# A change to a kernel

A Trainium2 kernel in raw Bass. Each change is traced through the code before it is run; then its result is given, and at the end why.

## The inputs

From the reference program:

~~~python
kernel_name = 'mk_recurrent_d2_jaxref_r8_ea5fa5'
~~~

The reference program's inputs, by name, type and shape:

~~~text
L0_attn_x: float32 [2, 512, 512]
L0_ffn_gate_w: float32 [512, 8]
L0_ffn_up_w: float32 [512, 1024]
L0_ffn_down_w: float32 [1024, 512]
L0_ffn_fc1_w: float32 [512, 256]
L0_ffn_fc2_w: float32 [256, 512]
L0_ffn_expert_w: float32 [256, 256]
L0_ffn_ln_gamma: float32 [512]
L0_ffn_ln_beta: float32 [512]
L1_attn_norm_w: float32 [512]
L1_attn_in_proj_w: float32 [18560, 512]
L1_attn_conv_w: float32 [10240, 4]
L1_attn_conv_b: float32 [10240]
L1_attn_dt_bias: float32 [128]
L1_attn_A_log: float32 [128]
L1_attn_Dp: float32 [128]
L1_attn_gnorm_w: float32 [8192]
L1_attn_out_proj_w: float32 [512, 8192]
L1_ffn_gate_q: int32 [1792, 512]
L1_ffn_gate_s: float32 [1792, 4]
L1_ffn_up_q: int32 [1792, 512]
L1_ffn_up_s: float32 [1792, 4]
L1_ffn_down_q: int32 [512, 1792]
L1_ffn_down_s: float32 [512, 14]
~~~

## The kernel

This version passes the check below. Parts that the changes do not touch are left out, as marked.

~~~python
from contextlib import ExitStack
import concourse.bass as bass
from concourse import mybir
F32 = mybir.dt.float32
U32 = mybir.dt.uint32
I32 = mybir.dt.int32
F32R = mybir.dt.float32r
ALU = mybir.AluOpType
ACT = mybir.ActivationFunctionType
P = 128
T = 1024
NT = T // P
D = 512
KD = D // P
NB = 2
SEQ = T // NB
TB = SEQ // P
# ... lines 18 to 24 left out
HEADS = 128
HP = 64
GROUPS = 8
NST = 128
HG = HEADS // GROUPS
CG = HG * HP
KC = CG // P
# ... lines 32 to 34 left out
KI = INT // P
# ... lines 36 to 38 left out
class Sems:
    def __init__(self, nc, ctx):
        self.nc, self.ctx = nc, ctx
    def __call__(self, name):
        return self.ctx.enter_context(self.nc.semaphore(name))
# ... lines 44 to 51 left out
    nc.tensor.matmul(dst, l_hi, r_hi, start=start, stop=False)
    nc.tensor.matmul(dst, l_hi, r_lo, start=False, stop=False)
    return nc.tensor.matmul(dst, l_lo, r_hi, start=False, stop=stop)
def layer0(nc, a, x1, x1_mv, ident, x1_dram, x1_stored, table):
    with ExitStack() as ctx:
        sem = Sems(nc, ctx)
        def sb(name, shape, dt=F32):
            return ctx.enter_context(nc.sbuf_tensor(name, shape, dt))
# ... lines 60 to 74 left out
        hid = xn
# ... lines 76 to 95 left out
        at = sb("at", [P, NT, 8], U32)
# ... lines 97 to 146 left out
        def _(sp):
# ... lines 148 to 172 left out
        def _(pe):
# ... lines 174 to 256 left out
        def _(act):
# ... lines 258 to 269 left out
            for n in range(NB):
# ... lines 271 to 302 left out
                for t in range(TB + 2):
                    g = n * TB + t
                    if t < TB:
# ... lines 306 to 310 left out
                        nc.scalar.activation(routed[:, t % 2, :], ps_a[:, i % 4, :], ACT.Copy,
                                             scale=rsum[:, g:g + 1]).then_inc(act_took, 1)
# ... lines 313 to 319 left out
        def _(dve):
# ... lines 321 to 345 left out
            for n in range(NB):
# ... lines 347 to 361 left out
                for t in range(TB):
# ... lines 363 to 369 left out
                    for j in range(1, TOPK):
                        add = nc.vector.scalar_tensor_tensor(mixed[:, t, :], shifted[:, g % 2, j, :], wexp[:, g, j:j + 1],
# ... lines 372 to 408 left out
        def _(pool):
# ... lines 410 to 430 left out
def layer1_inputs(nc, a, xn, mv, x1_stored, ident, ones, h_hi, h_lo, group_dram, acs_dram, g_dram):
    with ExitStack() as ctx:
        sem = Sems(nc, ctx)
        def sb(name, shape, dt=F32):
            return ctx.enter_context(nc.sbuf_tensor(name, shape, dt))
# ... lines 436 to 469 left out
        ps = ctx.enter_context(nc.psum_tensor("m_ps", [P, 8, 512], F32))
# ... lines 471 to 530 left out
        def pe_down(pe, i):
            m, first = i % KI, 4 if i < KI else 0
# ... lines 533 to 544 left out
        def pe_turn(src, first):
            for t in range(NT):
                mm = nc.tensor.transpose(ps[:, first + t // 4, (t % 4) * P:(t % 4 + 1) * P],
                                         src[:, t * P:(t + 1) * P], ident[:])
            mm.then_inc(turned, 1)
# ... lines 550 to 566 left out
        def act_out(act, j):
# ... lines 568 to 570 left out
            bank = j + 4 if j < TB else j - TB
# ... lines 572 to 579 left out
        def act_decay(act, n):
            for t in range(n * TB, (n + 1) * TB):
                act.wait_ge(acs_ready, t + 1)
                last = acs[:, (t + 1) * P - 1:(t + 1) * P]
# ... lines 584 to 668 left out
        def _(sp):
# ... lines 670 to 705 left out
        def _(pe):
# ... lines 707 to 760 left out
        def _(act):
# ... lines 762 to 810 left out
        def _(dve):
# ... lines 812 to 821 left out
            nc.vector.tensor_scalar(meansq[:], meansq[:], EPS, None, ALU.add).then_inc(meansq_ready, 1)
# ... lines 823 to 836 left out
            for m in range(KI):
# ... lines 838 to 841 left out
                for n in range(NB):
                    dve.wait_ge(silu_ready[n], m + 1)
                    nc.vector.tensor_tensor(gated[:, 0, :] if n == 0 else inner1[:, m, :], gated[:, n, :],
                                            ps[:, 2 * n + 1, :], ALU.mult).then_inc(inner_ready[n], 1)
                    if n == 0:
                        dve_in_lo(dve, m)
                if m == 0:
                    for n in range(NB):
                        dve.wait_ge(dt_proj, n + 1)
                        nc.vector.tensor_scalar(v[:, n, :], ps[:, 4 + n, :], dtb[:, 0:1], None,
                                                ALU.add).then_inc(v_ready, 1)
# ... lines 853 to 864 left out
        def _(pool):
# ... lines 866 to 887 left out
            for i in range(KI, 2 * KI):
                rest_down(i)
# ... lines 890 to 910 stand in the diff
        def sb(name, shape, dt=F32):
            return ctx.enter_context(nc.sbuf_tensor(name, shape, dt))
        mask = sb("s_mask", [P, P])
        par = sb("s_par", [P, 2, 66])
        steps = sb("s_steps", [P, 2, 3, TB, HG])
        cdecay = sb("s_cdecay", [P, 2, 2, HG])
        skip4 = sb("s_skip4", [P, 2, KC])
        w_raw = sb("s_w_raw", [P, 2, 2 * KD * P])
        w_hi = sb("s_w_hi", [P, 2, 2 * KD * P], F32R)
        w_lo = sb("s_w_lo", [P, 2, 2 * KD * P], F32R)
        wo_raw = sb("s_wo_raw", [P, 2, D])
# ... lines 922 to 928 stand in the diff
        hid = sb("s_hid", [P, KC, SEQ])
        gate = sb("s_gate", [P, KC, SEQ])
        b_l = sb("s_b_l", [P, 2, TB - 1, NST])
        cbt = sb("s_cbt", [P, 2, TB, P])
        hdt = sb("s_hdt", [P, 2, TB, P])
        hdd = sb("s_hdd", [P, 2, TB - 1, P])
        state = sb("s_state", [P, 2, TB - 1, P])
# ... lines 936 to 943 stand in the diff
        ssq = sb("s_ssq", [P, SEQ])
        meansq = sb("s_meansq", [P, TB])
        rms = sb("s_rms", [P, TB])
        rrms = sb("s_rrms", [P, TB])
        ps = ctx.enter_context(nc.psum_tensor("s_ps", [P, BANKS, 512], F32))
        ps_o = ctx.enter_context(nc.psum_tensor("s_ps_o", [P, TB, 512], F32))
        mask_loaded = sem("s_mask_loaded")
        par_loaded = [sem(f"s_par_loaded{b}") for b in range(2)]
        w_loaded = [sem(f"s_w_loaded{b}") for b in range(2)]
# ... lines 953 to 959 stand in the diff
        op_took = sem("s_op_took")
        w_hi_ready = sem("s_w_hi_ready")
# ... lines 962 to 964 left out
        skip_ready = sem("s_skip_ready")
        tap_ready = sem("s_tap_ready")
        conv_chain = sem("s_conv_chain")
        th_ready = sem("s_th_ready")
        tile_ready = sem("s_tile_ready")
        tg_ready = sem("s_tg_ready")
        state_chain = sem("s_state_chain")
        diff_ready = sem("s_diff_ready")
# ... lines 973 to 979 stand in the diff
        sq_ready = sem("s_sq_ready")
        ssq_ready = sem("s_ssq_ready")
        rms_ready = sem("s_rms_ready")
        rrms_ready = sem("s_rrms_ready")
        back = [sem(f"s_back{n}") for n in range(NB)]
# ... lines 985 to 987 left out
        class Unit:
# ... lines 989 to 991 left out
            def ahead(self, n):
                if n == 1:
                    return Unit(self.g + self.b, 1 - self.b, first=not self.scans)
                return self if n == 0 else Unit(self.g - 1 + self.b, 1 - self.b)
            def at(self, per, i):
                return self.u * per + i + 1
# ... lines 998 to 1019 stand in the diff
            return [c for c in range(NLOAD) if LOADS[c] == ("HG", k) or k == BC_SLOT and LOADS[c][0] == "BC"]
        def loads_at_start(k):
            return loads_of(k) if k == 0 else [LOADS.index(("HG", k))] if k == BC_SLOT else []
        def loads_ahead(k):
            return [c for c in loads_of(k + 1) if c not in loads_at_start(k + 1)] if k + 1 < KC else []
        def conv_tile(v, i):
            j = CONVS[i]
            return bT[:, v.b, :] if j == 0 else cT[:, v.b, :] if j == 1 else hid[:, j - 2, :]
        def channel_tile_before(un, k):
# ... lines 1029 to 1039 stand in the diff
            else:
                sp.wait_ge(out_ready, TB)
# ... lines 1042 to 1056 stand in the diff
                sp.wait_ge(out_ready, t + 1)
                sp.dma_start(out[:, t, :], acc[:, t, :]).then_inc(out_stored, 16)
        def sp_params(sp, v, wait):
            if wait is not None:
                sp.wait_ge(y_hi_ready, wait)
                sp.wait_ge(y_lo_ready, wait)
# ... lines 1063 to 1065 left out
            sp.dma_start(steps[:, v.b].rearrange("p s t h -> p s (t h)"),
                         src[:, :, v.b * TB * HG:(v.b + 1) * TB * HG]).then_inc(par_loaded[v.b], 16)
# ... lines 1068 to 1071 left out
        def sp_load(sp, v, c, free=True):
            slot, _ = load_slot(v, c)
# ... lines 1074 to 1077 left out
        def sp_rows(sp, v, k, free=True):
            for h in (2 * k, 2 * k + 1):
                if free:
                    sp.wait_ge(diff_ready, v.u * HG + h - 3)
                    sp.wait_ge(scale_ready, v.u * HG + h - 3)
                sp.dma_start(rows[:, h % 4, :], acs_dram[bass.ds(v.g * HG + h, 1), v.b * SEQ:(v.b + 1) * SEQ]
                             .to_broadcast((P, SEQ))).then_inc(rows_loaded[h % 4], 16)
        def sp_unit(sp, un):
# ... lines 1086 to 1088 left out
            for k in range(KC):
# ... lines 1090 to 1094 left out
                job = ("T", *divmod(k + 2, KC))
# ... lines 1096 to 1109 left out
        def pe_project(pe, v, c, half, dst, kind):
            slot, _ = load_slot(v, c)
            pe.wait_ge(w_hi_ready, v.at(NLOAD, c))
            pe.wait_ge(w_lo_ready, v.at(NLOAD, c))
            cols = slice(v.b * SEQ, (v.b + 1) * SEQ)
            for k in range(KD):
                at = slice((half * KD + k) * P, (half * KD + k + 1) * P)
                mm = three_passes(nc, dst, w_hi[:, slot, at], w_lo[:, slot, at], h_hi[:, k, cols], h_lo[:, k, cols],
# ... lines 1118 to 1124 stand in the diff
            mm.then_inc(done["CB"], 1)
        def pe_bt(pe, v, dst):
            for i in range(TB - 1):
                c = slice(i * P, (i + 1) * P)
                mm = nc.tensor.transpose(dst[:, c], bT[:, v.b, c], ident[:])
            mm.then_inc(done["BT"], 1)
        def pe_turn(pe, v, k, dst):
            pe.wait_ge(tile_ready, v.at(NCONV, CONVS.index(2 + k)))
            for i in range(TB):
                c = slice(i * P, (i + 1) * P)
                mm = nc.tensor.transpose(dst[:, c], hid[:, k, c], ident[:])
            mm.then_inc(done["T"], 1)
        def pe_state(pe, v, k, dst):
            pe.wait_ge(took["BT"], v.at(1, 0))
            pe.wait_ge(took["T"], v.at(KC, k))
            for i in range(TB - 1):
                mm = nc.tensor.matmul(dst[:, i * P:(i + 1) * P], b_l[:, v.b, i, :], hdd[:, k % 2, i, :],
                                      start=True, stop=True)
            mm.then_inc(done["ST"], 1)
        def pe_op(pe, v, k, tiles):
            if tiles[0] == 0:
                for s in (wo_hi_ready, wo_lo_ready, y_hi_ready, y_lo_ready):
                    pe.wait_ge(s, v.at(KC, k))
            for t in tiles:
                c = slice(t * P, (t + 1) * P)
                mm = three_passes(nc, ps_o[:, t, :], y_hi[:, k % 2, c], y_lo[:, k % 2, c], wo_hi[:, k % 2, :],
                                  wo_lo[:, k % 2, :], k == 0, k == KC - 1)
            if tiles[-1] == TB - 1:
                mm.then_inc(op_done, 1)
        def pe_ssq(pe, v, dst):
            pe.wait_ge(ssq_ready, v.at(KC - 1, KC - 2))
# ... lines 1156 to 1213 stand in the diff
            if not (first and c < 2):
                act_done(act, v, c - 2)
            nc.scalar.activation(w_hi[:, slot, :], w_raw[:, slot, :], ACT.Copy).then_inc(w_hi_ready, 1)
# ... lines 1217 to 1223 stand in the diff
            for h in (2 * k, 2 * k + 1):
                act.wait_ge(rows_loaded[h % 4], 16 * (v.u * (HG // 4) + h // 4 + 1))
                for i in range(TB):
                    c = slice(i * P, (i + 1) * P)
                    ins = nc.scalar.activation(lm[:, h % 4, c], rows[:, h % 4, c], ACT.Relu,
                                               bias=steps[:, v.b, 2, i, h:h + 1], scale=-1.0)
                ins.then_inc(diff_ready, 1)
        def act_exps(act, v, k):
            for h in (2 * k, 2 * k + 1):
                act.wait_ge(diff_ready, v.at(HG, h))
                nc.scalar.activation(lm[:, h % 4, :], lm[:, h % 4, :], ACT.Exp, scale=-1.0).then_inc(exp_ready, 1)
        def act_scale(act, v, k, first=False):
            if not first:
                act.wait_ge(took["OFF"], v.u * KC + k - 1)
            for h in (2 * k, 2 * k + 1):
                e = h % 2
                nc.scalar.activation(scale[e * HP:(e + 1) * HP, k % 2, :], rows[e * HP:(e + 1) * HP, h % 4, P:],
                                     ACT.Exp).then_inc(scale_ready, 1)
        def act_tap(act, v, i, src):
            j = CONVS[i]
            act.wait_ge(done["H"], v.at(NCONV, i))
            act.wait_ge(par_loaded[v.b], 48 * (v.g + 1))
            if not v.first or i >= 2:
                act.wait_ge(tile_ready, v.u * NCONV + i - 1)
# ... lines 1248 to 1256 stand in the diff
                act.wait_ge(took["G"], v.u * KC + k)
            nc.scalar.activation(tg[:], src, ACT.Tanh, scale=0.5).then_inc(tg_ready, 1)
        def act_y(act, un, k):
# ... lines 1260 to 1273 stand in the diff
                act.wait_ge(op_done, un.u * KC + k - 1)
            nc.scalar.activation(wo_hi[:, k % 2, :], wo_raw[:, k % 2, :], ACT.Copy).then_inc(wo_hi_ready, 1)
        def act_rms(act, v):
            act.wait_ge(ssq_took, v.at(1, 0))
# ... lines 1278 to 1284 stand in the diff
                two_on = (un.ahead(job[1]), job[2]) if exists(un, job) else None
                b_and_c = k == BC_SLOT and not un.last
                if tile:
                    act_tap(act, *tile)
# ... lines 1289 to 1328 stand in the diff
                if k >= 2 or not v.first:
                    dve.wait_ge(done["OFF"], v.u * KC + k - 1)
                nc.vector.tensor_copy(state[:, k % 2, 0, :], src[:, 0:P]).then_inc(state_chain, 1)
# ... lines 1332 to 1338 left out
            ins.then_inc(state_chain if c == 1 else took["ST"], 1)
        def dve_turn(dve, v, k, src):
            dve.wait_ge(done["T"], v.at(KC, k))
            pair = slice(2 * k, 2 * k + 2)
            by_head = src.rearrange("p (c h e) -> p c h e", c=TB, h=2)
            nc.vector.tensor_tensor(hdd[:, k % 2].rearrange("p c (h e) -> p c h e", h=2), by_head[:, 0:TB - 1],
                                    steps[:, v.b, 1, 0:TB - 1, pair].unsqueeze(3).to_broadcast((P, TB - 1, 2, HP)),
                                    ALU.mult)
# ... lines 1347 to 1356 stand in the diff
                dve.wait_ge(tap_ready, v.at(NCONV, i))
            else:
                dve.wait_ge(conv_chain, (v.u * NCONV + i) * 2 + d - 1)
# ... lines 1360 to 1373 stand in the diff
            nc.vector.tensor_tensor(cbt[:, v.b], src.rearrange("p (c i) -> p c i", c=TB),
                                    mask[:].unsqueeze(1).to_broadcast((P, TB, P)), ALU.mult).then_inc(took["CB"], 1)
        def dve_bt(dve, v, src):
            dve.wait_ge(done["BT"], v.at(1, 0))
            nc.vector.tensor_copy(b_l[:, v.b].rearrange("p c n -> p (c n)"), src[:, 0:3 * P]).then_inc(took["BT"], 1)
        def dve_skip(dve, v):
# ... lines 1380 to 1387 stand in the diff
            dve.wait_ge(ssq_done, v.at(1, 0))
            nc.vector.tensor_scalar(meansq[:], src[:, 3 * P:3 * P + TB], 1.0 / CG, 256 * EPS, ALU.mult,
                                    ALU.add).then_inc(ssq_took, 1)
        def dve_out(dve, v):
            dve.wait_ge(rms_ready, v.at(1, 0))
            nc.vector.reciprocal(rrms[:], rms[:]).then_inc(rrms_ready, 1)
            dve.wait_ge(rrms_ready, v.at(1, 0))
            dve.wait_ge(op_done, v.at(KC, KC - 1))
# ... lines 1396 to 1466 stand in the diff
            for t in range(TB, NT):
                dve_total(dve, t)
        def pool_w(pool, v, c):
            slot, _ = load_slot(v, c)
            pool.wait_ge(w_hi_ready, v.at(NLOAD, c))
            nc.gpsimd.tensor_tensor(w_lo[:, slot, :], w_raw[:, slot, :], w_hi[:, slot, :].bitcast(F32),
                                    ALU.subtract).then_inc(w_lo_ready, 1)
        def pool_sum(pool, un, k):
            pool.wait_ge(sq_ready, un.at(KC, k))
            if k > 1:
                pool.wait_ge(ssq_ready, un.u * (KC - 1) + k - 1)
            elif not un.first:
# ... lines 1479 to 1514 stand in the diff
            with eng.Fori(0, GROUPS - 1) as g:
                unit(eng, Unit(g, 1))
                unit(eng, Unit(g + 1, 0))
            unit(eng, Unit(GROUPS - 1, 1, last=True))
            if end:
                end(eng)
        with nc.Block() as block:
            @block.sync
            def _(sp):
                schedule(sp, sp_unit, sp_last)
            @block.tensor
            def _(pe):
                schedule(pe, pe_unit, pe_last)
            @block.scalar
            def _(act):
                schedule(act, act_unit, lambda e: act_rms(e, Unit(GROUPS - 1, 1)))
            @block.vector
            def _(dve):
                schedule(dve, dve_unit, dve_last)
            @block.gpsimd
            def _(pool):
                schedule(pool, pool_unit, None)
def program(nc, a, out):
    with ExitStack() as ctx:
        def sb(name, shape, dt=F32):
            return ctx.enter_context(nc.sbuf_tensor(name, shape, dt))
# ... lines 1541 to 1546 left out
        g_dram = dram("g_dram", [P, NT, D])
# ... lines 1548 to 1577 left out
def kernel(**inputs):
# ... lines 1579 to 1606 left out
    par = []
# ... lines 1608 to 1626 left out
~~~

## The check

Each version is built for the chip and then run in the instruction-level simulator with its race detector on. The run must end, and the outputs must be finite and agree with the reference within bounds. A version can fail by a data race, a semaphore race, a deadlock, NaN or inf, wrong values, a read of memory that it has not written, or a refusal by the build. The simulator fills memory that was never written with NaN and refuses most reads of bytes that still belong to an earlier tile.

## Change 1, to the kernel above

~~~diff
--- before.py
+++ after.py
@@ -890,21 +890,26 @@
 BC_SLOT = 2
 LOADS = [("HG", k) for k in range(BC_SLOT)] + [("BC", 0)] + [("HG", k) for k in range(BC_SLOT, KC)]
 NLOAD = len(LOADS)
-CONVS = [2 + k for k in range(BC_SLOT)] + [0, 1] + [2 + k for k in range(BC_SLOT, KC)]
+CONVS = [2 + k for k in range(BC_SLOT)] + [1, 0] + [2 + k for k in range(BC_SLOT, KC)]
 NCONV = len(CONVS)
+C_AT, B_AT = CONVS.index(1), CONVS.index(0)
 def slot_jobs(k):
     def ahead(i):
         return i // KC, i % KC
-    jobs = [("ST", *ahead(k + 1)), ("DIAG", 0, k), ("OFF", 0, k), ("T", *ahead(k + 2))]
+    before, after = ("Y", "X") if k < BC_SLOT else ("X", "Y")
+    jobs = [("C", ("OFF", 0, k)), ("B", ("DIAG", 0, k)), ("C", ("ST", *ahead(k + 1)))]
+    if k == 5:
+        jobs += [(before, ("CB", 1, 0))]
+    if k == 6:
+        jobs += [(before, ("BT", 1, 0))]
+    jobs += [("C", ("T", *ahead(k + 2)))]
     if k == BC_SLOT:
-        jobs += [("H", 1, CONVS.index(0)), ("H", 1, CONVS.index(1))]
-    if k == 5:
-        jobs += [("CB", 1, 0), ("BT", 1, 0)]
-    return jobs + [("G", 1, k), ("H", 1, CONVS.index(2 + k))]
-JOBS = [job for k in range(KC) for job in slot_jobs(k)]
+        jobs += [("Y", ("H", 1, C_AT)), ("X", ("H", 1, B_AT))]
+    return jobs + [("C" if k == BC_SLOT else before, ("G", 1, k)), (after, ("H", 1, CONVS.index(2 + k)))]
+JOBS = [job for k in range(KC) for _, job in slot_jobs(k)]
+ROLE = {job: role for k in range(KC) for role, job in slot_jobs(k)}
 PER = {"ST": KC, "DIAG": KC, "OFF": KC, "H": NCONV, "T": KC, "G": KC, "CB": 1, "BT": 1}
 BANKS = 4
-assert len(JOBS) % BANKS == 0
 def mixer(nc, a, acc, ident, ones, h_hi, h_lo, group_dram, acs_dram, x1_dram, g_dram, out):
     with ExitStack() as ctx:
         sem = Sems(nc, ctx)
@@ -922,7 +927,6 @@
         wo_hi = sb("s_wo_hi", [P, 2, D], F32R)
         wo_lo = sb("s_wo_lo", [P, 2, D], F32R)
         cv = sb("s_cv", [P, 2, SEQ])
-        th = sb("s_th", [P, 2, SEQ])
         tg = sb("s_tg", [P, SEQ])
         bT = sb("s_bT", [P, 2, SEQ])
         cT = sb("s_cT", [P, 2, SEQ])
@@ -936,8 +940,7 @@
         rows = sb("s_rows", [P, 4, SEQ])
         lm = sb("s_lm", [P, 4, SEQ])
         scale = sb("s_scale", [P, 2, 3 * P])
-        ysum = sb("s_ysum", [P, 2, SEQ])
-        yoff = sb("s_yoff", [P, 2, 3 * P])
+        yoff = sb("s_yoff", [P, 3 * P])
         y_hi = sb("s_y_hi", [P, 2, SEQ], F32R)
         y_lo = sb("s_y_lo", [P, 2, SEQ], F32R)
         sq = sb("s_sq", [P, 2, SEQ])
@@ -953,7 +956,7 @@
         wo_loaded = [sem(f"s_wo_loaded{b}") for b in range(2)]
         rows_loaded = [sem(f"s_rows_loaded{i}") for i in range(4)]
         done = {kind: sem(f"s_{kind.lower()}_done") for kind in PER}
-        took = {kind: sem(f"s_{kind.lower()}_took") for kind in PER}
+        took = {kind: sem(f"s_{kind.lower()}_took") for kind in PER if kind != "DIAG"}
         ssq_done = sem("s_ssq_done")
         ssq_took = sem("s_ssq_took")
         op_done = sem("s_op_done")
@@ -973,7 +976,7 @@
         exp_ready = sem("s_exp_ready")
         scale_ready = sem("s_scale_ready")
         m_ready = sem("s_m_ready")
-        pool_chain = sem("s_pool_chain")
+        y_chain = sem("s_y_chain")
         y_ready = sem("s_y_ready")
         y_hi_ready = sem("s_y_hi_ready")
         y_lo_ready = sem("s_y_lo_ready")
@@ -998,22 +1001,25 @@
         def exists(un, job):
             return not un.last if job[1] else un.scans
         def bank_free(pe, un, job):
-            pos, owner = JOBS.index(job) - BANKS, un
+            pos, owner = JOBS.index(job) - 1, un
             while True:
                 if pos < 0:
                     if not owner.scans:
                         return
-                    pos, owner = pos + len(JOBS), before(un)
-                if exists(owner, JOBS[pos]):
+                    pos, owner = pos + len(JOBS), before(owner)
+                if bank_of(owner, JOBS[pos]) == bank_of(un, job) and exists(owner, JOBS[pos]):
                     kind, ahead, i = JOBS[pos]
                     u = (un.u if owner is un else un.u - 1) + ahead
-                    pe.wait_ge(took[kind], u * PER[kind] + i + 1)
+                    pe.wait_ge(freed[kind], u * PER[kind] + i + 1)
                     return
-                pos -= BANKS
+                pos -= 1
         def before(un):
             return Unit(-1, 1) if un.first else un.ahead(-1)
-        def bank(job):
-            return ps[:, JOBS.index(job) % BANKS, :]
+        freed = {**took, "DIAG": y_lo_ready, "H": tile_ready}
+        def bank_of(un, job):
+            return {"B": 0, "C": 1, "X": 2 + un.b, "Y": 3 - un.b}[ROLE[job]]
+        def bank(un, job):
+            return ps[:, bank_of(un, job), :]
         def load_slot(v, c):
             return (v.b + c) % 2, NLOAD * v.g + (NLOAD * v.b + c) // 2 + 1
         def loads_of(k):
@@ -1029,11 +1035,12 @@
             if not (un.scans if k == 0 else not un.last):
                 return None
             i = CONVS.index(2 + (k - 1) % KC)
-            return un.ahead(1 if k else 0), i, bank(("H", 1, i))
+            return un.ahead(1 if k else 0), i, bank(un if k else before(un), ("H", 1, i))
         UNITS = NB * GROUPS
         x1_b = w_raw[:].rearrange("p b (h d) -> p (b h) d", d=D)
+        g_b = w_lo[:].rearrange("p b (h d) -> p (b h) d", d=D).bitcast(F32)
         def ffn_b(t):
-            return (cv if t % TB < 2 else th)[:, t % 2, :]
+            return g_b[:, t % TB, :]
         def sp_back(sp, n):
             if n == 0:
                 sp.wait_ge(w_lo_ready, UNITS * NLOAD)
@@ -1042,15 +1049,14 @@
             sp.dma_start(x1_b, x1_dram[:, n * TB:(n + 1) * TB, :]).then_inc(back[n], 16)
             if n == 0:
                 sp.wait_ge(tile_ready, UNITS * NCONV)
-            sp.dma_start(cv[:], g_dram[:, n * TB:n * TB + 2, :]).then_inc(back[n], 16)
-            sp.dma_start(th[:], g_dram[:, n * TB + 2:(n + 1) * TB, :]).then_inc(back[n], 16)
+            sp.dma_start(g_b, g_dram[:, n * TB:(n + 1) * TB, :]).then_inc(back[n], 16)
         def product(eng, tensor_tensor, t):
             eng.wait_ge(op_took, (UNITS - NB + t // TB) * TB + t % TB + 1)
-            eng.wait_ge(back[t // TB], 48)
+            eng.wait_ge(back[t // TB], 32)
             tensor_tensor(acc[:, t, :], acc[:, t, :], ffn_b(t), ALU.mult).then_inc(product_ready, 1)
         def dve_total(dve, t):
             dve.wait_ge(product_ready, t + 1)
-            dve.wait_ge(back[t // TB], 48)
+            dve.wait_ge(back[t // TB], 32)
             nc.vector.tensor_tensor(acc[:, t, :], acc[:, t, :], x1_b[:, t % TB, :], ALU.add).then_inc(out_ready, 1)
         def sp_out(sp, tiles):
             for t in tiles:
@@ -1118,7 +1124,7 @@
                                   k == 0, k == KD - 1)
             mm.then_inc(done[kind], 1)
         def pe_cb(pe, v, dst):
-            pe.wait_ge(tile_ready, v.at(NCONV, CONVS.index(1)))
+            pe.wait_ge(tile_ready, v.at(NCONV, B_AT))
             for i in range(TB):
                 c = slice(i * P, (i + 1) * P)
                 mm = nc.tensor.matmul(dst[:, c], bT[:, v.b, c], cT[:, v.b, c], start=True, stop=True)
@@ -1156,58 +1162,63 @@
             for t in range(TB):
                 mm = nc.tensor.matmul(dst[:, 3 * P + t:3 * P + t + 1], ssq[:, t * P:(t + 1) * P], ones[:, 0:1], start=True, stop=True)
             mm.then_inc(ssq_done, 1)
+        def pe_diag(pe, v, k, dst):
+            pe.wait_ge(m_ready, v.at(HG, 2 * k + 1))
+            pe.wait_ge(took["T"], v.at(KC, k))
+            for j in range(TB):
+                c = slice(j * P, (j + 1) * P)
+                for e in range(2):
+                    mm = nc.tensor.matmul(dst[e * HP:(e + 1) * HP, c], hdt[:, k % 2, j, e * HP:(e + 1) * HP],
+                                          lm[:, (2 * k + e) % 4, c], start=True, stop=True)
+            mm.then_inc(done["DIAG"], 1)
+        def pe_off(pe, v, k, dst):
+            pe.wait_ge(took["ST"], v.at(KC, k))
+            for j in range(TB - 1):
+                mm = nc.tensor.matmul(dst[:, j * P:(j + 1) * P], state[:, k % 2, j, :],
+                                      cT[:, v.b, (j + 1) * P:(j + 2) * P], start=True, stop=True)
+            mm.then_inc(done["OFF"], 1)
         def pe_unit(pe, un):
             prev = before(un)
             for k in range(KC):
                 done_pair = (un, k - 1) if k else (prev, KC - 1)
-                for job in slot_jobs(k):
+                for _, job in slot_jobs(k):
                     kind, n, i = job
-                    if exists(un, job):
-                        v = un.ahead(n)
-                        dst = bank(job)
-                        bank_free(pe, un, job)
-                        if kind == "CB":
-                            pe_cb(pe, v, dst)
-                        elif kind == "BT":
-                            pe_bt(pe, v, dst)
-                        elif kind == "ST":
-                            pe_state(pe, v, i, dst)
-                        elif kind == "T":
-                            pe_turn(pe, v, i, dst)
-                        elif kind == "H":
-                            j = CONVS[i]
-                            c, half = (LOADS.index(("BC", 0)), j) if j < 2 else (LOADS.index(("HG", j - 2)), 0)
-                            pe_project(pe, v, c, half, dst, "H")
-                        elif kind == "G":
-                            pe_project(pe, v, LOADS.index(("HG", i)), 1, dst, "G")
-                        elif kind == "DIAG":
-                            pe.wait_ge(m_ready, v.at(HG, 2 * k + 1))
-                            pe.wait_ge(took["T"], v.at(KC, k))
-                            for e in range(2):
-                                for j in range(TB):
-                                    c = slice(j * P, (j + 1) * P)
-                                    mm = nc.tensor.matmul(dst[e * HP:(e + 1) * HP, c],
-                                                          hdt[:, k % 2, j, e * HP:(e + 1) * HP],
-                                                          lm[:, (2 * k + e) % 4, c], start=True, stop=True)
-                            mm.then_inc(done["DIAG"], 1)
-                        else:
-                            if k == 0 and not un.first:
-                                pe_ssq(pe, prev, dst)
-                            pe.wait_ge(took["ST"], v.at(KC, k))
-                            for j in range(TB - 1):
-                                mm = nc.tensor.matmul(dst[:, j * P:(j + 1) * P], state[:, k % 2, j, :],
-                                                      cT[:, un.b, (j + 1) * P:(j + 2) * P], start=True, stop=True)
-                            mm.then_inc(done["OFF"], 1)
-                    if done_pair[0].scans and kind in ("DIAG", "OFF"):
-                        if kind == "DIAG" and done_pair[1] == 0 and not un.first:
+                    if kind == "T" and done_pair[0].scans:
+                        if done_pair[1] == 0 and not un.first:
                             pe.wait_ge(op_took, un.u * TB)
-                        pe_op(pe, *done_pair, (0, 1) if kind == "DIAG" else (2, 3))
+                        pe_op(pe, *done_pair, (0, 1))
+                        pe_op(pe, *done_pair, (2, 3))
+                    if not exists(un, job):
+                        continue
+                    v = un.ahead(n)
+                    dst = bank(un, job)
+                    bank_free(pe, un, job)
+                    if kind == "CB":
+                        pe_cb(pe, v, dst)
+                    elif kind == "BT":
+                        pe_bt(pe, v, dst)
+                    elif kind == "ST":
+                        if k == 0 and un.scans and not un.first:
+                            pe_ssq(pe, prev, dst)
+                        pe_state(pe, v, i, dst)
+                    elif kind == "T":
+                        pe_turn(pe, v, i, dst)
+                    elif kind == "H":
+                        j = CONVS[i]
+                        c, half = (LOADS.index(("BC", 0)), j) if j < 2 else (LOADS.index(("HG", j - 2)), 0)
+                        pe_project(pe, v, c, half, dst, "H")
+                    elif kind == "G":
+                        pe_project(pe, v, LOADS.index(("HG", i)), 1, dst, "G")
+                    elif kind == "DIAG":
+                        pe_diag(pe, v, k, dst)
+                    else:
+                        pe_off(pe, v, k, dst)
         def pe_last(pe):
             v = Unit(GROUPS - 1, 1)
             pe_op(pe, v, KC - 1, (0, 1))
             pe_op(pe, v, KC - 1, (2, 3))
             pe.wait_ge(took["OFF"], v.at(KC, KC - 1))
-            pe_ssq(pe, v, ps[:, 0, :])
+            pe_ssq(pe, v, bank(v, ("OFF", 0, KC - 1)))
         def act_w(act, v, c, first=False):
             slot, n = load_slot(v, c)
             act.wait_ge(w_loaded[slot], 16 * n)
@@ -1217,7 +1228,7 @@
         def act_done(eng, v, c):
             u = v.u if c >= 0 else v.u - 1
             kind, k = LOADS[c % NLOAD]
-            eng.wait_ge(done["H"], u * NCONV + CONVS.index(1 if kind == "BC" else 2 + k) + 1)
+            eng.wait_ge(done["H"], u * NCONV + (B_AT if kind == "BC" else CONVS.index(2 + k)) + 1)
         def act_diff(act, v, k, first=False):
             if not first:
                 act.wait_ge(done["DIAG"], v.u * KC + k - 1)
@@ -1248,9 +1259,9 @@
             nc.scalar.activation(cv[:, i % 2, :], src, ACT.Identity,
                                  bias=par[:, v.b, 40 + j:41 + j],
                                  scale=par[:, v.b, 4 * j + 3:4 * j + 4]).then_inc(tap_ready, 1)
-        def act_tanh(act, v, i):
+        def act_tanh(act, v, i, th):
             act.wait_ge(took["H"], v.at(NCONV, i))
-            nc.scalar.activation(th[:, i % 2, :], cv[:, i % 2, :], ACT.Tanh, scale=0.5).then_inc(th_ready, 1)
+            nc.scalar.activation(th, cv[:, i % 2, :], ACT.Tanh, scale=0.5).then_inc(th_ready, 1)
         def act_gate(act, v, k, src):
             act.wait_ge(done["G"], v.at(KC, k))
             if not v.first or k:
@@ -1260,14 +1271,14 @@
             act.wait_ge(y_ready, un.at(KC, k))
             if not (un.first and k < 2):
                 act.wait_ge(op_done, un.u * KC + k - 1)
-            nc.scalar.activation(y_hi[:, k % 2, :], ysum[:, k % 2, :], ACT.Copy,
+            nc.scalar.activation(y_hi[:, k % 2, :], bank(un, ("DIAG", 0, k)), ACT.Copy,
                                  scale=par[:, un.b, 58 + k:59 + k]).then_inc(y_hi_ready, 1)
         def act_sq(act, un, k):
             if k >= 2:
                 act.wait_ge(ssq_ready, un.u * (KC - 1) + max(k - 2, 1))
             elif not un.first:
                 act.wait_ge(ssq_ready, un.u * (KC - 1))
-            nc.scalar.activation(sq[:, k % 2, :], ysum[:, k % 2, :], ACT.Square).then_inc(sq_ready, 1)
+            nc.scalar.activation(sq[:, k % 2, :], bank(un, ("DIAG", 0, k)), ACT.Square).then_inc(sq_ready, 1)
         def act_wo(act, un, k):
             act.wait_ge(wo_loaded[k % 2], 16 * (un.u * (KC // 2) + k // 2 + 1))
             if not (un.first and k < 2):
@@ -1278,7 +1289,6 @@
             nc.scalar.activation(rms[:], meansq[:], ACT.Sqrt).then_inc(rms_ready, 1)
         def act_unit(act, un):
             v = un.ahead(1)
-            b_at, c_at = CONVS.index(0), CONVS.index(1)
             for k in range(KC):
                 tile = channel_tile_before(un, k)
                 job = ("T", *divmod(k + 2, KC))
@@ -1289,40 +1299,34 @@
                 if not un.last:
                     for c in loads_at_start(k):
                         act_w(act, v, c, not un.scans)
-                if not un.scans and not b_and_c:
-                    for c in loads_ahead(k):
-                        act_w(act, v, c, not un.scans)
+                    if not b_and_c:
+                        for c in loads_ahead(k):
+                            act_w(act, v, c, not un.scans)
+                if un.scans:
+                    act_wo(act, un, k)
                 if two_on:
                     act_diff(act, *two_on, not un.scans)
+                    act_scale(act, *two_on, not un.scans)
                 if tile:
-                    act_tanh(act, *tile[:2])
+                    act_tanh(act, *tile)
                 if k == 0 and un.scans and not un.first:
                     act_rms(act, un.ahead(-1))
                 if two_on:
                     act_exps(act, *two_on)
-                    act_scale(act, *two_on, not un.scans)
+                if un.scans:
+                    act_y(act, un, k)
+                    act_sq(act, un, k)
                 if b_and_c:
-                    act_tap(act, v, b_at, bank(("H", 1, b_at)))
-                if un.scans:
-                    act_wo(act, un, k)
-                if k == 0 and not un.last:
-                    act_gate(act, v, k, bank(("G", 1, k)))
-                if un.scans and not un.last and not b_and_c:
+                    c_bank, b_bank = bank(un, ("H", 1, C_AT)), bank(un, ("H", 1, B_AT))
+                    act_tap(act, v, C_AT, c_bank)
+                    act_tap(act, v, B_AT, b_bank)
+                    act_tanh(act, v, C_AT, c_bank)
+                if not un.last:
+                    act_gate(act, v, k, bank(un, ("G", 1, k)))
+                if b_and_c:
+                    act_tanh(act, v, B_AT, b_bank)
                     for c in loads_ahead(k):
                         act_w(act, v, c, not un.scans)
-                if un.scans:
-                    act_y(act, un, k)
-                if b_and_c:
-                    act_tap(act, v, c_at, bank(("H", 1, c_at)))
-                    act_tanh(act, v, b_at)
-                if k and not un.last:
-                    act_gate(act, v, k, bank(("G", 1, k)))
-                if b_and_c:
-                    for c in loads_ahead(k):
-                        act_w(act, v, c, not un.scans)
-                    act_tanh(act, v, c_at)
-                if un.scans:
-                    act_sq(act, un, k)
         def dve_state(dve, v, k, src, c):
             if c == 0:
                 dve.wait_ge(done["ST"], v.at(KC, k))
@@ -1347,10 +1351,6 @@
             nc.vector.tensor_tensor(hdt[:, k % 2].rearrange("p c (h e) -> p c h e", h=2), by_head,
                                     steps[:, v.b, 0, :, pair].unsqueeze(3).to_broadcast((P, TB, 2, HP)),
                                     ALU.mult).then_inc(took["T"], 1)
-        def dve_m(dve, v, h):
-            dve.wait_ge(exp_ready, v.at(HG, h))
-            nc.vector.tensor_tensor(lm[:, h % 4, :], lm[:, h % 4, :], cbt[:, v.b].rearrange("p c i -> p (c i)"),
-                                    ALU.mult).then_inc(m_ready, 1)
         def dve_conv(dve, v, i, src, d):
             j = CONVS[i]
             if d == 1:
@@ -1360,14 +1360,12 @@
             dst = cv[:, i % 2, d:]
             nc.vector.scalar_tensor_tensor(dst, src[:, 0:SEQ - d], par[:, v.b, 4 * j + 3 - d:4 * j + 4 - d],
                                            dst, ALU.mult, ALU.add).then_inc(conv_chain if d < 3 else took["H"], 1)
-        def dve_silu(dve, v, i):
+        def dve_silu(dve, v, i, th):
             dve.wait_ge(th_ready, v.at(NCONV, i))
-            nc.vector.scalar_tensor_tensor(conv_tile(v, i), th[:, i % 2, :], 1.0, cv[:, i % 2, :], ALU.add,
+            nc.vector.scalar_tensor_tensor(conv_tile(v, i), th, 1.0, cv[:, i % 2, :], ALU.add,
                                            ALU.mult).then_inc(tile_ready, 1)
         def dve_gate(dve, v, k, src):
             dve.wait_ge(tg_ready, v.at(KC, k))
-            if not v.first:
-                dve.wait_ge(y_ready, (v.u - 1) * KC + k + 1)
             nc.vector.scalar_tensor_tensor(gate[:, k, :], tg[:], 1.0, src, ALU.add, ALU.mult).then_inc(took["G"], 1)
         def dve_cb(dve, v, src):
             dve.wait_ge(done["CB"], v.at(1, 0))
@@ -1380,8 +1378,8 @@
             dve.wait_ge(par_loaded[v.b], 48 * (v.g + 1))
             nc.vector.tensor_scalar(skip4[:, v.b], par[:, v.b, 50:58], 4.0, None, ALU.mult).then_inc(skip_ready, 1)
         def dve_y_lo(dve, un, k):
-            dve.wait_ge(y_hi_ready, un.at(KC, k))
-            nc.vector.scalar_tensor_tensor(y_lo[:, k % 2, :], ysum[:, k % 2, :], par[:, un.b, 58 + k:59 + k],
+            dve.wait_ge(sq_ready, un.at(KC, k))
+            nc.vector.scalar_tensor_tensor(y_lo[:, k % 2, :], bank(un, ("DIAG", 0, k)), par[:, un.b, 58 + k:59 + k],
                                            y_hi[:, k % 2, :].bitcast(F32), ALU.mult,
                                            ALU.subtract).then_inc(y_lo_ready, 1)
         def dve_ssq(dve, v, src):
@@ -1396,71 +1394,85 @@
             for t in range(TB):
                 nc.vector.scalar_tensor_tensor(acc[:, v.b * TB + t, :], ps_o[:, t, :], rrms[:, t:t + 1],
                                                acc[:, v.b * TB + t, :], ALU.mult, ALU.add).then_inc(op_took, 1)
-        def dve_y(dve, un, k):
-            dve.wait_ge(done["DIAG"], un.at(KC, k))
-            if not (un.first and k < 2):
-                dve.wait_ge(sq_ready, un.u * KC + k - 1)
-                dve.wait_ge(y_lo_ready, un.u * KC + k - 1)
-            dve.wait_ge(skip_ready, un.at(1, 0))
-            nc.vector.scalar_tensor_tensor(ysum[:, k % 2, :], hid[:, k, :], skip4[:, un.b, k:k + 1],
-                                           bank(("DIAG", 0, k)), ALU.mult, ALU.add).then_inc(took["DIAG"], 1)
+        def dve_yoff(dve, un, k):
             dve.wait_ge(done["OFF"], un.at(KC, k))
             dve.wait_ge(scale_ready, un.at(HG, 2 * k + 1))
-            if k == 0 and not un.first:
-                dve_ssq(dve, un.ahead(-1), bank(("OFF", 0, 0)))
-            nc.vector.tensor_tensor(yoff[:, k % 2, :], bank(("OFF", 0, k))[:, 0:3 * P], scale[:, k % 2, :],
+            nc.vector.tensor_tensor(yoff[:], bank(un, ("OFF", 0, k))[:, 0:3 * P], scale[:, k % 2, :],
                                     ALU.mult).then_inc(took["OFF"], 1)
+        def dve_y_skip(dve, un, k):
+            y = bank(un, ("DIAG", 0, k))
+            dve.wait_ge(done["DIAG"], un.at(KC, k))
+            dve.wait_ge(skip_ready, un.at(1, 0))
+            nc.vector.scalar_tensor_tensor(y, hid[:, k, :], skip4[:, un.b, k:k + 1], y, ALU.mult,
+                                           ALU.add).then_inc(y_chain, 1)
+        def dve_y_carried(dve, un, k):
+            y = bank(un, ("DIAG", 0, k))[:, P:]
+            dve.wait_ge(y_chain, (un.u * KC + k) * 2 + 1)
+            dve.wait_ge(took["OFF"], un.at(KC, k))
+            nc.vector.tensor_tensor(y, y, yoff[:], ALU.add).then_inc(y_chain, 1)
+        def dve_y_gated(dve, un, k):
+            y = bank(un, ("DIAG", 0, k))
+            dve.wait_ge(y_chain, (un.u * KC + k) * 2 + 2)
+            nc.vector.tensor_tensor(y, y, gate[:, k, :], ALU.mult).then_inc(y_ready, 1)
         def dve_unit(dve, un):
             v = un.ahead(1)
-            b_at, c_at = CONVS.index(0), CONVS.index(1)
             if not un.scans:
                 dve.wait_ge(mask_loaded, 16)
             for k in range(KC):
                 st_job, turn_job = ("ST", *divmod(k + 1, KC)), ("T", *divmod(k + 2, KC))
                 tile = channel_tile_before(un, k)
-                for c in range(TB - 1):
-                    if exists(un, st_job):
-                        after = un.ahead(st_job[1]), st_job[2]
-                        if c < 2:
-                            dve_m(dve, after[0], 2 * after[1] + c)
-                        dve_state(dve, *after, bank(st_job), c)
-                    if tile:
-                        dve_conv(dve, *tile, c + 1)
+                st = (un.ahead(st_job[1]), st_job[2], bank(un, st_job)) if exists(un, st_job) else None
                 if un.scans:
-                    dve_y(dve, un, k)
+                    dve_yoff(dve, un, k)
                 if tile:
-                    dve_silu(dve, *tile[:2])
+                    dve_conv(dve, *tile, 1)
+                    dve_conv(dve, *tile, 2)
+                if st:
+                    if k == 0 and un.scans and not un.first:
+                        dve_ssq(dve, un.ahead(-1), st[2])
+                    dve_state(dve, *st, 0)
+                if un.scans:
+                    dve_y_skip(dve, un, k)
+                if st:
+                    dve_state(dve, *st, 1)
+                if tile:
+                    dve_conv(dve, *tile, 3)
+                if st:
+                    dve_state(dve, *st, 2)
+                if k == 5 and not un.last:
+                    dve_cb(dve, v, bank(un, ("CB", 1, 0)))
+                if k == 6 and not un.last:
+                    dve_bt(dve, v, bank(un, ("BT", 1, 0)))
+                if un.scans:
+                    dve_y_carried(dve, un, k)
+                    dve_y_gated(dve, un, k)
+                if tile:
+                    dve_silu(dve, *tile)
+                if exists(un, turn_job):
+                    dve_turn(dve, un.ahead(turn_job[1]), turn_job[2], bank(un, turn_job))
+                if k == 3 and not un.last:
+                    dve_skip(dve, v)
                 if k == 0 and un.scans and not un.first:
                     dve_out(dve, un.ahead(-1))
-                if exists(un, turn_job):
-                    dve_turn(dve, un.ahead(turn_job[1]), turn_job[2], bank(turn_job))
-                if not un.last:
-                    if k == 5:
-                        dve_cb(dve, v, bank(("CB", 1, 0)))
-                        dve_bt(dve, v, bank(("BT", 1, 0)))
-                    if k == 3:
-                        dve_skip(dve, v)
+                if un.scans:
+                    dve_y_lo(dve, un, k)
                 if k == BC_SLOT and not un.last:
+                    c_bank, b_bank = bank(un, ("H", 1, C_AT)), bank(un, ("H", 1, B_AT))
                     for d in (1, 2, 3):
-                        dve_conv(dve, v, b_at, bank(("H", 1, b_at)), d)
-                    if un.scans:
-                        dve_y_lo(dve, un, k)
-                    dve_conv(dve, v, c_at, bank(("H", 1, c_at)), 1)
-                    dve_silu(dve, v, b_at)
-                    dve_conv(dve, v, c_at, bank(("H", 1, c_at)), 2)
-                    dve_gate(dve, v, k, bank(("G", 1, k)))
-                    dve_conv(dve, v, c_at, bank(("H", 1, c_at)), 3)
-                    dve_silu(dve, v, c_at)
-                else:
-                    if not un.last:
-                        dve_gate(dve, v, k, bank(("G", 1, k)))
-                    if un.scans:
-                        dve_y_lo(dve, un, k)
-                    if un.last and 3 <= k < 3 + TB:
-                        dve_total(dve, k - 3)
+                        dve_conv(dve, v, C_AT, c_bank, d)
+                    dve_conv(dve, v, B_AT, b_bank, 1)
+                    dve_silu(dve, v, C_AT, c_bank)
+                    dve_conv(dve, v, B_AT, b_bank, 2)
+                    dve_gate(dve, v, k, bank(un, ("G", 1, k)))
+                    dve_conv(dve, v, B_AT, b_bank, 3)
+                    dve_silu(dve, v, B_AT, b_bank)
+                elif not un.last:
+                    dve_gate(dve, v, k, bank(un, ("G", 1, k)))
+                if un.last and 3 <= k < 3 + TB:
+                    dve_total(dve, k - 3)
         def dve_last(dve):
             v = Unit(GROUPS - 1, 1)
-            dve_ssq(dve, v, ps[:, 0, :])
+            dve_ssq(dve, v, bank(v, ("OFF", 0, KC - 1)))
             dve_out(dve, v)
             for t in range(TB, NT):
                 product(dve, nc.vector.tensor_tensor, t)
@@ -1479,36 +1491,38 @@
                 pool.wait_ge(ssq_done, un.u)
             nc.gpsimd.tensor_tensor(ssq[:], sq[:, 0, :] if k == 1 else ssq[:], sq[:, k % 2, :],
                                     ALU.add).then_inc(ssq_ready, 1)
-        def pool_y(pool, un, k):
-            pool.wait_ge(took["OFF"], un.at(KC, k))
-            nc.gpsimd.tensor_tensor(ysum[:, k % 2, P:], ysum[:, k % 2, P:], yoff[:, k % 2, :],
-                                    ALU.add).then_inc(pool_chain, 1)
-            pool.wait_ge(pool_chain, un.at(KC, k))
-            nc.gpsimd.tensor_tensor(ysum[:, k % 2, :], ysum[:, k % 2, :], gate[:, k, :],
-                                    ALU.mult).then_inc(y_ready, 1)
+        def pool_m(pool, v, k):
+            pool.wait_ge(took["CB"], v.at(1, 0))
+            for h in (2 * k, 2 * k + 1):
+                pool.wait_ge(exp_ready, v.at(HG, h))
+                nc.gpsimd.tensor_tensor(lm[:, h % 4, :], lm[:, h % 4, :], cbt[:, v.b].rearrange("p c i -> p (c i)"),
+                                        ALU.mult).then_inc(m_ready, 1)
+        def pool_wo(pool, un, k):
             pool.wait_ge(wo_hi_ready, un.at(KC, k))
             nc.gpsimd.tensor_tensor(wo_lo[:, k % 2, :], wo_raw[:, k % 2, :], wo_hi[:, k % 2, :].bitcast(F32),
                                     ALU.subtract).then_inc(wo_lo_ready, 1)
         def pool_unit(pool, un):
             v = un.ahead(1)
             for k in range(KC):
-                if un.scans:
-                    if k > 1:
-                        pool_sum(pool, un, k - 1)
-                    elif k == 0 and not un.first:
-                        pool_sum(pool, un.ahead(-1), KC - 1)
+                job = ("ST", *divmod(k + 1, KC))
+                b_and_c = k == BC_SLOT and not un.last
+                if exists(un, job):
+                    pool_m(pool, un.ahead(job[1]), job[2])
                 if not un.last:
                     for c in loads_at_start(k):
                         pool_w(pool, v, c)
+                    if not b_and_c:
+                        for c in loads_ahead(k):
+                            pool_w(pool, v, c)
                 if un.scans:
-                    pool_y(pool, un, k)
-                if not un.last:
+                    pool_wo(pool, un, k)
+                    if k:
+                        pool_sum(pool, un, k)
+                if b_and_c:
                     for c in loads_ahead(k):
                         pool_w(pool, v, c)
-                elif 2 <= k < 2 + TB:
+                if un.last and 2 <= k < 2 + TB:
                     product(pool, nc.gpsimd.tensor_tensor, k - 2)
-            if un.last:
-                pool_sum(pool, un, KC - 1)
         def schedule(eng, unit, end):
             unit(eng, Unit(-1, 1))
             unit(eng, Unit(0, 0, first=True))
~~~

### Trace

1. Hunks in order.
- `CONVS` puts C (1) before B (0), so `C_AT`=2 and `B_AT`=3. `slot_jobs` gains roles and a new order.
- `th` is removed. `ysum` is removed and `yoff` becomes single. `took["DIAG"]` is dropped, and `pool_chain` becomes `y_chain`.
- `bank_free`, `freed` and `bank_of` give B=0, C=1, X=2+b, Y=3-b.
- `g_b` over `w_lo` replaces the `cv`/`th` landing; the `back` waits become 32.
- `pe_cb` waits on `B_AT`. `pe_diag` and `pe_off` are split out. `pe_ssq` moves into the ST bank, and both `pe_op` halves go before T.
- `act_tanh` writes the H bank. `act_y` and `act_sq` read the DIAG bank, and the ACT order changes.
- `dve_m` becomes `pool_m`. The y arithmetic moves to DVE, in place in PSUM bank 0. `dve_y_lo` waits on `sq_ready`.
- Pool loses `pool_y` and gains `pool_m` and `pool_wo`.

2. Bank walk. Slot 0 of a unit with b=0: OFF in 1, DIAG in 0, ST in 1, T in 1, G in Y=3, H in X=2. Slot 2: C projection in 3, B projection in 2, G in 1, H(2) in 3. Slots 3 to 7: G in 2, H in 3. The next unit has b=1, so G of slot 0 lands in Y=2, freed by `took["G"]` of slot 7 (the CB and BT jobs in X came earlier). H lands in X=3, which held H(7) and is freed by its `tile_ready`, produced by `dve_silu` in slot 0. `before(owner)` goes back one unit and `u = un.u - 1 + ahead` matches that. For unit 0 the walk ends at `if not owner.scans: return` for DIAG. The bank map is consistent.

3. Does the tanh into the H bank overwrite inputs still needed? `act.wait_ge(took["H"], v.at(NCONV, i))` follows the third convolution step, the last reader of the projection. PE reuse waits on `tile_ready`, after `dve_silu` reads `th`. DVE has one PSUM input there, the other being `cv`. The output is fp32 and legal in PSUM.

4. Y chain in bank 0. PE signals `done["DIAG"]`. `dve_y_skip` brings `y_chain` to 2n+1; `dve_y_carried` waits for 2n+1 and makes it 2n+2; `dve_y_gated` waits for 2n+2 and increments `y_ready`. For n=0 the values are 1 and 2, for n=127 they are 255 and 256. Each op has one PSUM input plus SBUF operands. ACT reads twice after `y_ready`, then `dve_y_lo` waits `sq_ready`. ScalarE is a strict FIFO by the Trainium skill's page on the tensor engine, so `y_hi` precedes the square. Then `freed["DIAG"] = y_lo_ready` guards PE. Single `yoff` is read by the carried add and rewritten a slot later, after the `y_chain` wait for 2n+2. This chain is ordered.

5. Deadlock over slot k. PE DIAG(k) needs `m_ready` from Pool slot k-1 and `y_lo` of k-1. `y_lo` of k-1 needs ACT's square of slot k-1 and PE's T of slot k-1. T of k needs `took["ST"]`, which DVE gives in `dve_state(..., 2)` before `dve_turn`. PE's op for k-1 needs `y_lo` of k-1 and `pool_wo` of k-1, both earlier slots. ACT's `act_diff` for k+2 waits DIAG(k), whose inputs do not depend on that slot of ACT. `pool_m` for k+1 takes exps from ACT slot k-1. At slot 7 `took["CB"]` of the next unit was given in slot 5. No cycle.

6. Slot 2 order. ACT: tap C (needs tile 0), tap B (needs tile 1), tanh C, gate, tanh B. DVE: three C steps, B step 1, silu C, B step 2, gate, B step 3, silu B. Each needs only earlier entries. PE's H(2) in Y waits tile C, given before silu B. Weight load c=4 waits `B_AT`, the last use of the BC slot. It closes.

7. Tail. `g_b` covers 2×1024 words as 4×512, matching four tiles of `g_dram`. Its write follows all `w_lo_ready` and all `tile_ready`; the last H on PE follows the last G, so `w_lo` has no reader left. Two DMAs of 16 give 32 per `back[n]`. `x1_b` is unchanged.

8. Sum of squares. `act_sq` at k≥2 waits `ssq_ready` for sum max(k-2,1), the last reader of that half. `pool_sum` k=1 waits `ssq_done` at `un.u`, issued by PE in slot 0. Sum 7 now comes in slot 7, before PE's wait for it. Counts agree at 7 per unit.

9. Who shares the ssq bank? In PE slot 0 of every unit after the first: `bank_free` for ST waits `took["OFF"]`; then `pe_ssq(pe, prev, dst)` writes columns 384..387 of bank 1 and increments `ssq_done`; immediately `pe_state(pe, v, i, dst)` writes columns 0..383 of the same bank 1. Its waits are `took["BT"]` of this unit, given in slot 6 of the previous unit, and `took["T"]` for channel tile 1, given in slot 7. Both were met long before, so PE does not pause for DVE.

10. Where does DVE read? Slot 0 runs `dve_yoff`, two convolution steps, then `dve_ssq(dve, un.ahead(-1), st[2])`, then `dve_state(dve, *st, 0)`. `dve_ssq` waits only `ssq_done` and reads `src[:, 3 * P:3 * P + TB]`. The wait `done["ST"]` stands inside `dve_state`, after that read. Is another order hidden in between? The waits before it are `done["OFF"]`, `scale_ready`, `tap_ready` and `conv_chain`; none follows the ST matmuls. In the other direction PE's ST does not wait `ssq_took`. So a VectorE read and TensorE writes of one bank, all quadrants, are unordered.

11. Disjoint columns do not help: the Trainium skill's PSUM page says a different address in the same bank and quadrant still collides, and asks for guards by bank. Before the change `dve_ssq` came after `done["OFF"]`, the last writer sharing its bank, so the reader had been held until PE left the bank. The removed placement took that order with it. If DVE is already at `ssq_done` when the late `ssq_ready` releases PE, the overlap also happens in time.

12. `pe_last` and `dve_last`: PE waits `took["OFF"]`, writes ssq alone in bank 1, and nothing follows. That instance is clean; `Unit(0, 1)` slot 0 is the first bad one.

13. Weighing. Bank order, counts, operands and the tail all close. The one open place is the bank 1 read by `dve_ssq` against the ST matmuls, in every unit after the first. The forecast is a PSUM bank conflict reported as a data race; the remaining doubt is whether the detector counts disjoint columns.

Verdict before the run: it fails with a data race (chance of passing: 30 in 100).

### Result

The version failed with a data race.

~~~text
PsumBankConflict: PSUM bank conflict (core 0): DVE READ(s_ps) and the earlier PE WRITE(s_ps) both use PSUM bank 1, partitions 0-31, and nothing orders them: the earlier instruction is PE instruction #2408 and engine DVE is only synchronized with PE instructions through #2405.
Prior Instruction I-5845 :  PE Matmult out=[dt.float32@s_ps_set+768:[[2048, 128], [1, 128]]] in=[dt.float32@s_hdd_set+640:[[768, 128], [1, 128]], dt.float32@s_b_l_set+640:[[768, 128], [1, 128]]] start_tensor_calc=True stop_tensor_calc=True tile_size=(128, 128) tile_position=(0, 0)  update:S[s_st_done]++1
Current Instruction I-9728 : DVE TensorScalarPtr wait:S[s_ssq_done]>=R[DVE_tmp_9700] out=[dt.float32@s_meansq_set:[[4, 128], [1, 4]]] in=[dt.float32@s_ps_set+896:[[2048, 128], [1, 4]], 0.0009765625, 0.00256] op0=AluOpType.mult reverse0=False op1=AluOpType.add reverse1=False apply_transpose=False is_tensor_scalar_addr=False is_scalar_tensor_tensor=False is_tensor_tensor_scan=False negate_second_output=False  update:S[s_ssq_took]++1
~~~

## Trying a fix

Steps 9 to 11 found it. DVE I-9728, released by `s_ssq_done`, reads bank 1 from word 896; PE I-5845, #2408, is an ST matmul writing words 768 to 895 there, and DVE knows PE only through #2405. `dve_ssq` needs `done["ST"]` first.

~~~diff
--- before.py
+++ after.py
@@ -1430,4 +1430,5 @@
                 if st:
                     if k == 0 and un.scans and not un.first:
+                        dve.wait_ge(done["ST"], st[0].at(KC, st[1]))
                         dve_ssq(dve, un.ahead(-1), st[2])
                     dve_state(dve, *st, 0)
~~~

The read now follows the last ST matmul, whose start flag leaves columns 384 to 387 intact, as OFF did before. PE's next bank 1 write, T, waits `took["ST"]`, given after the read. ST(1) needs only `took` counts of earlier slots, so no cycle appears, and `dve_state` waits for the same count anyway. `dve_last` has no later writer. The remaining risk is a second fault elsewhere in the large reordering that this first message hid. Chance of passing: 85 in 100.

The patched version passed the check.

The run confirms the added `done["ST"]` wait; the patched version was not run on a chip. The patch cures the fault and gives up only the overlap of the `dve_ssq` read with the ST matmuls. A `ssq_took` wait on PE between `pe_ssq` and `pe_state` is another place to mend. "ST(1) needs only `took` counts of earlier slots" is false: `bank_free` also waits for `took["OFF"]` of slot 0, which `dve_yoff` gives before the new wait.

## Why change 1 failed

The deciding rule comes from the Trainium skill's PSUM page: guard by bank and quadrant, not by address. Before the change the `done["OFF"]` wait protected the read, OFF being the job that shared its bank. A chip could be harmed too: that page reports a TensorE write against a VectorE read of one bank and quadrant raising `PSUM_COLLISION`, with mostly wrong data read, disjoint columns included.

The trace in hindsight. Steps 9 to 11 decided it and hold. Step 12 named `Unit(0, 1)` slot 0 as the first bad place, which fits the message's operands: the `s_b_l` offset 640 gives b=1, and the `s_hdd` offset 640 gives an odd k, here 1. Step 7's closing of the `g_b` landing holds too: the printed wait on `out_ready` covers the second landing. The first result settles the doubt in step 13: the checker counts disjoint columns of a bank as a conflict. The patched version passed, so the check found no second fault behind this one.

To carry over. When a result is moved into a PSUM bank that another job writes afterwards in the same quadrants, check that the reader on the other engine waits for that later job's `done`, or that the job waits for the reader. Disjoint columns do not separate them.
